# A change to a kernel

A Trainium2 kernel in raw Bass. Each change is traced through the code before it is run; then its result is given, and at the end why.

## The inputs

From the reference program:

~~~python
kernel_name = 'mk_cond_resid_d1_seqx_r8_198ce9'
_drawn_inputs = setup_inputs
def setup_inputs(seed: int=0):
    np.random.seed(seed)
    _w = jnp.asarray
    def _rec_inputs():
        import jax
        import jax.numpy as jnp
        _rk = jax.random.key(seed)
        x = 7.22e-05 + 1 * jax.random.normal(jax.random.fold_in(_rk, 1), (32, 128, 128), jnp.float32)
        _lenS = 128 - jax.random.randint(jax.random.fold_in(_rk, 7), (32,), 0, max(1, 128 // 4) + 1, jnp.int32)
        _lenS2 = 128 - jax.random.randint(jax.random.fold_in(_rk, 8), (32,), 0, max(1, 128 // 4) + 1, jnp.int32)
        cond_8 = -0.104238 + 1.01173 * jax.random.normal(jax.random.fold_in(_rk, 11), (32, 8), jnp.float32)
        return (x, cond_8)
    x, cond_8 = _rec_inputs()
    def _L0_cond_setup():
        import jax, jax.numpy as jnp
        import numpy as np
        TOP_K = 2
        NUM_MOE_LAYERS = 12
        def _gemma_mlp(x, gate_w, up_w, down_w):
            g = jnp.einsum('bsh,hi->bsi', x, gate_w)
            u = jnp.einsum('bsh,hi->bsi', x, up_w)
            return jnp.einsum('bsi,ih->bsh', jax.nn.gelu(g, approximate=True) * u, down_w)
        key = jax.random.key(seed)
        ks = jax.random.split(key, 8)
        B, S, H, I, E = (32, 32, 128, 512, 8)
        std = 0.02
        return {'x': jax.random.normal(ks[0], (B, S, H), jnp.float32), 'router_logits': jax.random.normal(ks[1], (B, E), jnp.float32), 'skill_gate': jax.random.normal(ks[2], (E, H, I), jnp.float32) * std, 'skill_up': jax.random.normal(ks[3], (E, H, I), jnp.float32) * std, 'skill_down': jax.random.normal(ks[4], (E, I, H), jnp.float32) * std, 'shared_gate': jax.random.normal(ks[5], (H, I), jnp.float32) * std, 'shared_up': jax.random.normal(ks[6], (H, I), jnp.float32) * std, 'shared_down': jax.random.normal(ks[7], (I, H), jnp.float32) * std}
    _L0_cond_all = _L0_cond_setup()
    _L0_cond_in = {k: v for k, v in _L0_cond_all.items() if k in ('skill_gate', 'skill_up', 'skill_down', 'shared_gate', 'shared_up', 'shared_down')}
    del _L0_cond_all
    return {'x': x, 'cond_8': cond_8, 'L0_cond_skill_gate': _L0_cond_in['skill_gate'], 'L0_cond_skill_up': _L0_cond_in['skill_up'], 'L0_cond_skill_down': _L0_cond_in['skill_down'], 'L0_cond_shared_gate': _L0_cond_in['shared_gate'], 'L0_cond_shared_up': _L0_cond_in['shared_up'], 'L0_cond_shared_down': _L0_cond_in['shared_down']}
def setup_inputs(seed=0):
    import zlib
    import numpy as np
    out = dict(_drawn_inputs(seed))
    spreads = {}
    factors = {'cond_8': 7.115,
     'L0_cond_skill_gate': 6.409,
     'L0_cond_skill_up': 6.323,
     'L0_cond_skill_down': 6.326,
     'L0_cond_shared_gate': 4.734,
     'L0_cond_shared_up': 4.652,
     'L0_cond_shared_down': 4.649}
    for name, (base, spread) in spreads.items():
        noise = np.random.default_rng([zlib.crc32(name.encode()), seed]).standard_normal(out[name].shape)
        drawn = base * np.exp(spread * noise) if base else spread * noise
        out[name] = jnp.asarray(drawn.astype(out[name].dtype))
    for name, factor in factors.items():
        out[name] = (out[name] * factor).astype(out[name].dtype)
    return out
~~~

## The kernel

This version passes the check below. Parts that the changes do not touch are left out, as marked.

~~~python
from contextlib import ExitStack
import concourse.bass as bass
from concourse import mybir
ALU = mybir.AluOpType
ACT = mybir.ActivationFunctionType
AX = mybir.AxisListType
F32 = mybir.dt.float32
F16 = mybir.dt.float16
BF16 = mybir.dt.bfloat16
I32 = mybir.dt.int32
U32 = mybir.dt.uint32
P = 128
TOP_K = 2
# ... lines 14 to 18 left out
HIDDEN_SHIFT = float(2.0 ** -43)
NORM_FLOOR = float(2.0 ** -40)
def build(nc, xT, cond, skills, shared, outT):
    B, E = cond.shape
    H = xT.shape[0]
    S = xT.shape[1] // B
    W = shared.shape[1]
    I = W // 3
    C = I // P
    GR = 512 // S
    G = B // GR
    GN = GR * S
    assert H == P and S == P and I == GN and C == 4 and G == 8 and E == 8
    GATE, UP, DOWN = 0, 1, 2
    SH = G * C
    SK = B * TOP_K
    STEPS = SH + SK
    LAG = 6
    NH = LAG + 1
    N32 = 4
    NG = 3
    ctx = ExitStack()
    with ctx:
        def sb(name, shape, dt):
            return ctx.enter_context(nc.sbuf_tensor(name, shape, dt))
        def ps(name, shape, dt=F32):
            return ctx.enter_context(nc.psum_tensor(name, shape, dt))
        def sem(name):
            return ctx.enter_context(nc.semaphore(name))
        xT32 = sb("xT32", [P, B * S], F32)
        x2 = sb("x2", [P, B, 2, S], F16)
        wsh32 = sb("wsh32", [P, W], F32)
        wsh = sb("wsh", [P, 3, 2, I], F16)
        wsk32 = sb("wsk32", [P, 3 * E * I], F32)
        wsk = sb("wsk", [P, 3 * 2 * E * I], F16)
        gel = sb("gel", [P, NG, GN], F32)
        h32 = sb("h32", [P, N32, GN], F32)
        h2 = sb("h2", [P, NH, C, 2, S], F16)
        zeros = sb("zeros", [P, GN], BF16)
        ones = sb("ones", [P, P], BF16)
        ident = sb("ident", [P, P], F32)
        diag = sb("diag", [P, 4, P], BF16)
        DC, GC, UC, XC, KC = 0, 1, 2, 3, 3 + G
        NS = 6 + G
        n_all = sb("n_all", [P, NS], F32)
        e_bits = sb("e_bits", [P, NS], U32)
        s_bits = sb("s_bits", [P, NS], I32)
        i_bits = sb("i_bits", [P, NS], I32)
        sc = s_bits[:, :].bitcast(F32)
        inv = i_bits[:, :].bitcast(F32)
        sh_gate = sb("sh_gate", [P, G], F32)
        sh_factor = sb("sh_factor", [P, G], F32)
        sh_inv = sb("sh_inv", [P, G], F32)
        sk_gate = sb("sk_gate", [P, G], F32)
        sk_factor = sb("sk_factor", [P, B, TOP_K], F32)
        sk_inv = sb("sk_inv", [P, G], F32)
        tmp_g = sb("tmp_g", [P, 2, G], F32)
        tmp_k = sb("tmp_k", [P, 3, G], F32)
        logits = sb("logits", [B, E], F32)
        neg_max = sb("neg_max", [B, 1], F32)
        expv = sb("expv", [B, E], F32)
        expsum = sb("expsum", [B, 1], F32)
        rsum = sb("rsum", [B, 1], F32)
        probs = sb("probs", [B, E], F32)
        top_v = sb("top_v", [B, 8], F32)
        top_i = sb("top_i", [B, 8], U32)
        pair = sb("pair", [B, 1], F32)
        rpair = sb("rpair", [B, 1], F32)
        w_raw = sb("w_raw", [B, TOP_K], F32)
        w_live = sb("w_live", [B, TOP_K], F32)
        route = sb("route", [B, 2 * TOP_K], F32)
        warm = sb("warm", [B, 2], F32)
        ones32 = sb("ones32", [B, P], F32)
        spread = sb("spread", [B, B, 2 * TOP_K], F32)
        wexp = sb("wexp", [P, B, TOP_K], F32)
        PER_WORD = 2 * GR
        digit = sb("digit", [1, G, PER_WORD], F32)
        digits = sb("digits", [1, G, PER_WORD], F32)
        words_f = sb("words_f", [1, G], F32)
        words = sb("words", [1, G], I32)
        g_ps = [ps(f"g_ps{k}", [P, GN]) for k in range(2)]
        u_ps = [ps(f"u_ps{k}", [P, GN]) for k in range(2)]
# ... lines 101 to 107 stand in the diff
        zeroed = sem("zeroed")
        consts = sem("consts")
        r_negmax = sem("r_negmax")
        r_exp = sem("r_exp")
        r_step = sem("r_step")
        r_spread = sem("r_spread")
        r_routed = sem("r_routed")
        r_wexp = sem("r_wexp")
        r_words = sem("r_words")
        gram_ok = sem("gram_ok")
        diag_ok = sem("diag_ok")
        norm_ok = sem("norm_ok")
        n_red = sem("n_red")
        s_step = sem("s_step")
        scaled = sem("scaled")
        t_step = sem("t_step")
        tab_sh = sem("tab_sh")
        tab_inv = sem("tab_inv")
        tab_sk = sem("tab_sk")
        x_hi_ok = sem("x_hi_ok")
        x_lo_ok = sem("x_lo_ok")
        sh_hi_ok = sem("sh_hi_ok")
        sh_lo_ok = sem("sh_lo_ok")
        sk_hi_ok = sem("sk_hi_ok")
        sk_lo_ok = sem("sk_lo_ok")
        g_ready = sem("g_ready")
        u_ready = sem("u_ready")
# ... lines 135 to 140 stand in the diff
        group_added = sem("group_added")
        row_added = sem("row_added")
        stored = sem("stored")
# ... lines 144 to 157 stand in the diff
            return xT32[:, j * GN:(j + 1) * GN].rearrange("p (r s) -> p r s", r=GR)
        def piece_of(n):
            kind, g = divmod(n, E // EG)
            w = EG * I
            a = (kind * E // EG + g) * w
            hi, lo = ((2 * kind + part) * E * I + g * w for part in range(2))
            return kind, wsk32[:, a:a + w], wsk[:, hi:hi + w], wsk[:, lo:lo + w]
        def high_bits(ap):
            return ap.bitcast(BF16).rearrange("p (n two) -> p n two", two=2)[:, :, 1]
        def hidden_hi(t):
            return h2[:, t % NH, :, 0, :]
        def hidden_lo(t):
            return h2[:, t % NH, :, 1, :]
        def hidden_full(t):
            return h32[:, t % N32, :].rearrange("p (c s) -> p c s", c=C)
        block = ctx.enter_context(nc.Block())
        @block.sync
        def _(sp):
# ... lines 176 to 183 stand in the diff
                sp.wait_ge(row_added, GR * (j + 1))
                sp.dma_start(outT[:, j * GN:(j + 1) * GN], xT32[:, j * GN:(j + 1) * GN]).then_inc(stored, 16)
            for a, b in ((B - GR, B - 1), (B - 1, B)):
                sp.wait_ge(row_added, b)
                sp.dma_start(outT[:, a * S:b * S], xT32[:, a * S:b * S]).then_inc(stored, 16)
            sp.wait_ge(stored, 16 * (G + 1))
        @block.gpsimd
        def _(pool):
            nc.gpsimd.memset(zeros[:, :], 0.0).then_inc(zeros_ok, 1)
            nc.gpsimd.memset(ones32[:, :], 1.0).then_inc(consts, 1)
            nc.gpsimd.memset(ones[:, :], 1.0).then_inc(consts, 1)
            nc.gpsimd.memset(ident[:, :], 0.0).then_inc(zeroed, 1)
            pool.wait_ge(zeroed, 1)
            nc.gpsimd.affine_select(out=ident[:, :], in_=ident[:, :], compare_op=ALU.not_equal, fill=1.0, base=0,
                                    pattern=[[-1, P]], channel_multiplier=1).then_inc(consts, 1)
# ... lines 199 to 214 stand in the diff
            act.wait_ge(cond_in, 16)
            nc.scalar.activation(expv[:, :], logits[:, :], ACT.Exp, bias=neg_max[:, 0:1],
                                 accum_out=expsum[:, :]).then_inc(r_exp, 1)
            nc.scalar.activation(warm[:, 1:2], ones32[:, 0:1], ACT.Gelu_apprx_tanh)
            def shared_high(q):
                col = (GC, UC, DC)[q]
                nc.scalar.activation(wsh[:, q, 0, :], wsh32[:, q * I:(q + 1) * I], ACT.Copy,
                                     scale=sc[:, col:col + 1]).then_inc(sh_hi_ok, 1)
            def gelu(t):
                act.wait_ge(g_ready, t + 1)
# ... lines 225 to 231 stand in the diff
                                     scale=scale).then_inc(gelu_ok, 1)
            def cast(t):
                act.wait_ge(h_ok, t + 1)
                nc.scalar.copy(hidden_hi(t), hidden_full(t)).then_inc(hi_ok, 1)
            def x_high(j):
                act.wait_ge(scaled, (FIRST if j == 0 else X_NEXT if j < XA else X_REST) + 1)
                nc.scalar.activation(x_part(j, 0), x_full(j), ACT.Copy, scale=sc[:, XC + j:XC + j + 1]).then_inc(x_hi_ok, 1)
            def skill_high(n):
                kind, w, hi, _ = piece_of(n)
                act.wait_ge(scaled, K_GATE + kind + 1)
# ... lines 242 to 260 stand in the diff
                if t in PIECES:
                    skill_high(PIECES[t])
            cast(STEPS - 1)
        @block.vector
        def _(dve):
            def mask(n):
                a, b = COLS[n]
                dve.wait_ge(gram_ok, n + 1)
                nc.vector.scalar_tensor_tensor(
                    out=diag[:, 0:b - a, :], in0=n_ps[0][:, 0:(b - a) * P].rearrange("p (k i) -> p k i", i=P),
                    scalar=NORM_FLOOR, in1=ident[:, :].unsqueeze(1).broadcast_to([P, b - a, P]),
                    op0=ALU.add, op1=ALU.mult).then_inc(diag_ok, 1)
            def scales(n):
                a, b = COLS[n]
                dve.wait_ge(norm_ok, n + 1)
                nc.vector.tensor_reduce(n_all[:, a:b], n_ps[1][:, 0:(b - a) * P].rearrange("p (k i) -> p k i", i=P),
                                        AX.X, ALU.max).then_inc(n_red, 1)
                dve.wait_ge(n_red, n + 1)
                nc.vector.tensor_scalar(e_bits[:, a:b], n_all[:, a:b].bitcast(U32), 1, EXP_MASK,
                                        ALU.logical_shift_right, ALU.bitwise_and).then_inc(s_step, 1)
                dve.wait_ge(s_step, n + 1)
                nc.vector.tensor_scalar(i_bits[:, a:b], e_bits[:, a:b], 1.0, INV_FIELD * ONE_EXP, ALU.mult, ALU.add)
# ... lines 283 to 290 stand in the diff
                kind, w, hi, lo = piece_of(n)
# ... lines 292 to 311 stand in the diff
                                        ALU.mult, ALU.mult).then_inc(tab_sh, 1)
                dve.wait_ge(tab_sh, n)
# ... lines 314 to 322 stand in the diff
                nc.vector.tensor_scalar(tmp_k[:, 0, :], ix, inv[:, KC + 1:KC + 2], 1.0 / HIDDEN_SHIFT,
# ... lines 324 to 330 stand in the diff
                                        wexp[:, :, :].rearrange("p (j r) k -> p j (r k)", r=GR), ALU.mult)
                nc.vector.scalar_tensor_tensor(out=sk_inv[:, :], in0=tmp_k[:, 0, :], scalar=inv[:, KC + 2:KC + 3],
                                               in1=sk_gate[:, :], op0=ALU.mult, op1=ALU.mult).then_inc(tab_sk, 1)
                dve.wait_ge(tab_sk, 1)
# ... lines 335 to 358 stand in the diff
                dve.wait_ge(r_exp, 1)
                nc.vector.reciprocal(rsum[:, :], expsum[:, :]).then_inc(r_step, 1)
                dve.wait_ge(r_step, 1)
                nc.vector.tensor_scalar(probs[:, :], expv[:, :], rsum[:, 0:1], None, ALU.mult).then_inc(r_step, 1)
                dve.wait_ge(r_step, 2)
                nc.vector.max(top_v[:, :], probs[:, :]).then_inc(r_step, 1)
                dve.wait_ge(r_step, 3)
                nc.vector.max_index(top_i[:, :], top_v[:, :], probs[:, :]).then_inc(r_step, 1)
                nc.vector.tensor_tensor(pair[:, :], top_v[:, 0:1], top_v[:, 1:2], ALU.add).then_inc(r_step, 1)
            def routing_weights():
                dve.wait_ge(r_step, 5)
                nc.vector.tensor_copy(route[:, TOP_K:], top_i[:, 0:TOP_K]).then_inc(r_step, 1)
                nc.vector.reciprocal(rpair[:, :], pair[:, :]).then_inc(r_step, 1)
                dve.wait_ge(r_step, 7)
                nc.vector.tensor_scalar(w_raw[:, :], top_v[:, 0:TOP_K], rpair[:, 0:1], None, ALU.mult).then_inc(r_step, 1)
                dve.wait_ge(r_step, 8)
                nc.vector.tensor_scalar(w_live[:, :], w_raw[:, :], 1.0 / NUM_MOE_LAYERS, None, ALU.mult).then_inc(r_step, 1)
                dve.wait_ge(r_step, 9)
                nc.vector.scalar_tensor_tensor(out=route[:, 0:TOP_K], in0=w_raw[:, :], scalar=1.0 - 1.0 / NUM_MOE_LAYERS,
                                               in1=w_live[:, :], op0=ALU.mult, op1=ALU.add).then_inc(r_step, 1)
                dve.wait_ge(r_step, 10)
                for q in range(2 * TOP_K):
                    nc.vector.tensor_scalar(spread[:, :, q], ident[0:B, 0:B], route[:, q:q + 1], None, ALU.mult).then_inc(r_spread, 1)
            def routed_tables():
                routed = n_ps[1][:, P:P + 2 * TOP_K * B].rearrange("p (b q) -> p b q", b=B)
                dve.wait_ge(r_routed, 1)
                nc.vector.tensor_copy(wexp[:, :, :], routed[:, :, 0:TOP_K]).then_inc(r_wexp, 1)
                nc.vector.tensor_tensor(digits[:, :, :].rearrange("p j (r k) -> p (j r) k", k=TOP_K), routed[0:1, :, TOP_K:],
                                        digit[:, :, :].rearrange("p j (r k) -> p (j r) k", k=TOP_K), ALU.mult).then_inc(r_words, 1)
                dve.wait_ge(r_words, 1)
                nc.vector.tensor_reduce(words_f[:, :], digits[:, :, :], AX.X, ALU.add).then_inc(r_words, 1)
                dve.wait_ge(r_words, 2)
                nc.vector.tensor_copy(words[:, :], words_f[:, :]).then_inc(r_words, 1)
            dve.wait_ge(cond_in, 16)
            nc.vector.tensor_reduce(neg_max[:, :], logits[:, :], AX.X, ALU.max, negate=True).then_inc(r_negmax, 1)
# ... lines 394 to 412 stand in the diff
                    if n == X_NEXT:
                        shared_tables(1, XA, 2)
                    if n == X_REST:
                        shared_tables(XA, G, 3)
                        inverse_table()
                if t == ROUTE_AT + 1:
# ... lines 419 to 429 stand in the diff
            for b in range((STEPS - SH - LAG - 1) // TOP_K, B):
                add_row(b)
        @block.tensor
        def _(pe):
            def keep_warm(n):
                for _ in range(n):
                    nc.tensor.matmul(g_ps[1][:, :], zeros[:, 0:P], zeros[:, :], start=True, stop=True)
            def gram(out, src, start):
                n = src.shape[1] // P
                for i in range(n):
                    block_ap = high_bits(src[:, i * P:(i + 1) * P])
                    last = nc.tensor.matmul(out, block_ap, block_ap, start=(start and i == 0), stop=(i == n - 1),
                                            skip_group_check=True)
                return last
            def spread_norms(n):
                a, b = COLS[n]
                pe.wait_ge(diag_ok, n + 1)
                nc.tensor.matmul(n_ps[1][:, 0:(b - a) * P], ones[:, :], diag[:, 0:b - a, :].rearrange("p k i -> p (k i)"),
                                 start=True, stop=True).then_inc(norm_ok, 1)
            def gate_up_first(c, q):
# ... lines 450 to 459 stand in the diff
                    w_hi, w_lo = (wsh[:, q, part, c * P:(c + 1) * P] for part in range(2))
                    pe.wait_ge(gelu_ok if q == GATE else h_ok, t - 1)
# ... lines 462 to 480 stand in the diff
                if c == C - 1:
                    last.then_inc(group_done, 1)
            def weights(e512, kind, part, c):
                return wsk[:, bass.ds(e512 + ((2 * kind + part) * E * I + c * P), P)]
            def half_skill(t, kind, e512):
                b = (t - SH) // TOP_K
                xh, xl = x2[:, b, 0, :], x2[:, b, 1, :]
                w_hi, w_lo = ([weights(e512, kind, part, c) for c in range(C)] for part in range(2))
                for ap in w_hi + w_lo:
                    pe.lower_ap(ap, for_matmul_weights=True)
                pe.wait_ge(gelu_ok if kind == GATE else h_ok, t - 1)
                for c in range(C):
                    cols = (g_ps, u_ps)[kind][t % 2][:, c * S:(c + 1) * S]
                    nc.tensor.matmul(cols, w_hi[c], xh, start=True, stop=False)
                    nc.tensor.matmul(cols, w_hi[c], xl, start=False, stop=False)
                    last = nc.tensor.matmul(cols, w_lo[c], xh, start=False, stop=True)
                last.then_inc((g_ready, u_ready)[kind], 1)
            def down_skill(t, e512):
                b, k = divmod(t - SH, TOP_K)
                out = o_ps[b % 2][:, 0:S]
                w_hi, w_lo = ([weights(e512, DOWN, part, c) for c in range(C)] for part in range(2))
                for ap in w_hi + w_lo:
                    pe.lower_ap(ap, for_matmul_weights=True)
                if k == 0 and b >= 2:
# ... lines 505 to 511 stand in the diff
                    nc.tensor.matmul(out, w_hi[c], lo, start=False, stop=False)
                    last = nc.tensor.matmul(out, w_lo[c], hi, start=False, stop=(k == TOP_K - 1 and c == C - 1))
                if k == TOP_K - 1:
                    last.then_inc(row_done, 1)
# ... lines 516 to 548 stand in the diff
                        if n == 0:
                            pe.wait_ge(sk_in[kind], 16)
                            pe.wait_ge(diag_ok, K_GATE + kind)
                        a = (kind * E + 2 * n) * I
                        for half in range(2):
                            last = gram(n_ps[0][:, 0:P], wsk32[:, a + half * I:a + (half + 1) * I], n == 0 and half == 0)
                        if n == 3:
                            last.then_inc(gram_ok, 1)
                if t == ROUTE_AT:
                    pe.wait_ge(r_spread, 2 * TOP_K)
# ... lines 559 to 566 stand in the diff
                skip_runtime_bounds_check_because="eight numbers of 0 to E - 1, three bits each")
            def shifted(t):
                n, m = divmod(t - SH, PER_WORD)
                s = word[n] >> (3 * m)
                pe.lower_val(s)
                return s
            def masked(s):
                e = s & (E - 1)
                pe.lower_val(e)
                return e
            def columns(e):
                a = e * I
                pe.lower_val(a)
                return a
            e512 = {SH: columns(masked(shifted(SH)))}
# ... lines 582 to 587 stand in the diff
                    ahead = shifted(t + 1)
                half_skill(t, GATE, e512[t])
                if more:
                    ahead = masked(ahead)
                half_skill(t, UP, e512[t])
                if more:
                    e512[t + 1] = columns(ahead)
                if t - LAG < SH:
                    down_shared(t - LAG)
                else:
                    if t - LAG == SH:
                        pe.wait_ge(sk_lo_ok, 3 * E // EG)
                    down_skill(t - LAG, e512[t - LAG])
            for t in range(STEPS - LAG, STEPS):
                down_skill(t, e512[t])
def kernel(x, cond_8, L0_cond_skill_gate, L0_cond_skill_up, L0_cond_skill_down, L0_cond_shared_gate,
           L0_cond_shared_up, L0_cond_shared_down):
    import numpy as np
    import concourse.bacc as bacc
    from concourse.bass_utils import run_bass_kernel_spmd
    x, cond = np.asarray(x), np.ascontiguousarray(cond_8)
    sg, su, sd = np.asarray(L0_cond_skill_gate), np.asarray(L0_cond_skill_up), np.asarray(L0_cond_skill_down)
    hg, hu, hd = np.asarray(L0_cond_shared_gate), np.asarray(L0_cond_shared_up), np.asarray(L0_cond_shared_down)
    B, S, H = x.shape
    E, _, I = sg.shape
    C = I // 128
    xT = np.ascontiguousarray(x.transpose(2, 0, 1).reshape(H, B * S))
    skills = np.ascontiguousarray(np.concatenate(
        [sg.transpose(1, 0, 2).reshape(128, -1), su.transpose(1, 0, 2).reshape(128, -1),
         sd.reshape(E, C, 128, H).transpose(2, 0, 1, 3).reshape(128, -1)], axis=1))
    shared = np.ascontiguousarray(np.concatenate([hg, hu, hd.reshape(C, 128, H).transpose(1, 0, 2).reshape(128, C * H)], axis=1))
    arrays = {"xT": xT, "cond": cond, "skills": skills, "shared": shared}
    nc = bacc.Bacc("TRN2", target_bir_lowering=False, num_devices=1)
    aps = {n: nc.dram_tensor(n, a.shape, mybir.dt.from_np(a.dtype), kind="ExternalInput").ap() for n, a in arrays.items()}
    outT = nc.dram_tensor("outT", xT.shape, F32, kind="ExternalOutput").ap()
    build(nc, aps["xT"], aps["cond"], aps["skills"], aps["shared"], outT)
    got = run_bass_kernel_spmd(nc, [arrays], core_ids=[0]).results[0]["outT"]
    return np.ascontiguousarray(got.reshape(H, B, S).transpose(1, 2, 0))
~~~

## The check

Each version is built for the chip and then run in the instruction-level simulator with its race detector on. The run must end, and the outputs must be finite and agree with the reference within bounds. A version can fail by a data race, a semaphore race, a deadlock, NaN or inf, wrong values, a read of memory that it has not written, or a refusal by the build. The simulator fills memory that was never written with NaN and refuses most reads of bytes that still belong to an earlier tile.

## Change 1, to the kernel above

~~~diff
--- before.py
+++ after.py
@@ -101,7 +101,7 @@
         o_ps = [ps(f"o_ps{k}", [P, GN]) for k in range(2)]
         n_ps = [ps(f"n_ps{k}", [P, GN]) for k in range(2)]
         cond_in = sem("cond_in")
-        x_in = [sem(f"x_in{n}") for n in range(3)]
+        x_in = [sem(f"x_in{n}") for n in range(4)]
         sh_in = [sem(f"sh_in{q}") for q in range(3)]
         sk_in = [sem(f"sk_in{q}") for q in range(3)]
         zeros_ok = sem("zeros_ok")
@@ -135,6 +135,7 @@
         gelu_ok = sem("gelu_ok")
         h_ok = sem("h_ok")
         hi_ok = sem("hi_ok")
+        first_down = sem("first_down")
         lo_ok = sem("lo_ok")
         group_done = sem("group_done")
         row_done = sem("row_done")
@@ -144,14 +145,20 @@
         FIRST, X_NEXT, X_REST, K_GATE, K_UP, K_DOWN = range(6)
         XA = 4
         COLS = [(DC, XC + 1), (XC + 1, XC + XA), (XC + XA, XC + G), (KC, KC + 1), (KC + 1, KC + 2), (KC + 2, KC + 3)]
-        GRAM_AT = {1: X_NEXT, 3: X_REST}
-        K_STEPS = [5, 10, 15]
-        MASK_AT = {1: X_NEXT, 4: X_REST, 9: K_GATE, 14: K_UP, 19: K_DOWN}
-        SPREAD_AT = {2: X_NEXT, 5: X_REST, 10: K_GATE, 15: K_UP, 20: K_DOWN}
+        def group(t):
+            return (t // C + G - 1) % G
+        GRAM_AT = {2: X_NEXT, 4: X_REST}
+        K_STEPS = [5, 9, 13]
+        MASK_AT = {1: FIRST, 2: X_NEXT, 4: X_REST, 8: K_GATE, 12: K_UP, 16: K_DOWN}
+        SPREAD_AT = {3: X_NEXT, 5: X_REST, 9: K_GATE, 13: K_UP, 17: K_DOWN}
         ROUTE_AT = 7
-        X_AT = {2: 1, 3: 2, 4: 3, 5: 0, 6: 4, 7: 5, 8: 6, 9: 7}
+        X_AT = {4: 1, 7: 2, 10: 3, 13: 4, 15: 5, 17: 6, 35: 7}
         EG = 2
         PIECES = {12 + 2 * n: n for n in range(3 * E // EG)}
+        def lag(t):
+            return 3 if t < 12 else 4 if t < 18 else 5 if t < 24 else LAG
+        def down_of(t):
+            return t - lag(t)
         def x_part(j, part):
             return x2[:, j * GR:(j + 1) * GR, part, :]
         def x_full(j):
@@ -176,8 +183,8 @@
             sp.dma_start(logits[:, :], cond).then_inc(cond_in, 16)
             for q in (GATE, UP, DOWN):
                 sp.dma_start(wsh32[:, q * I:(q + 1) * I], shared[:, q * I:(q + 1) * I]).then_inc(sh_in[q], 16)
-            sp.dma_start(xT32[:, GN:XA * GN], xT[:, GN:XA * GN]).then_inc(x_in[1], 16)
-            sp.dma_start(xT32[:, XA * GN:], xT[:, XA * GN:]).then_inc(x_in[2], 16)
+            for n, (a, b) in enumerate(((0, 1), (1, XA), (XA, G - 1))):
+                sp.dma_start(xT32[:, a * GN:b * GN], xT[:, a * GN:b * GN]).then_inc(x_in[1 + n], 16)
             for q in (GATE, UP, DOWN):
                 sp.dma_start(wsk32[:, q * E * I:(q + 1) * E * I], skills[:, q * E * I:(q + 1) * E * I]).then_inc(sk_in[q], 16)
             for j in range(G - 1):
@@ -199,16 +206,16 @@
             for m in range(PER_WORD):
                 last = nc.gpsimd.memset(digit[:, :, m], float(8 ** m))
             last.then_inc(consts, 1)
-            for t in range(STEPS):
-                pool.wait_ge(hi_ok, t + 1)
+            for t in range(C, STEPS):
+                pool.wait_ge(hi_ok, t - C + 1)
                 if t in X_AT:
-                    pool.wait_ge(x_lo_ok, list(X_AT).index(t) + 1)
+                    pool.wait_ge(x_lo_ok, X_AT[t] + 1)
                 if t in PIECES:
                     pool.wait_ge(sk_lo_ok, PIECES[t] + 1)
                 nc.gpsimd.tensor_tensor(hidden_lo(t), hidden_full(t), hidden_hi(t), ALU.subtract).then_inc(lo_ok, 1)
         @block.scalar
         def _(act):
-            act.dma_start(xT32[:, 0:GN], xT[:, 0:GN]).then_inc(x_in[0], 16)
+            act.dma_start(xT32[:, (G - 1) * GN:], xT[:, (G - 1) * GN:]).then_inc(x_in[0], 16)
             act.wait_ge(consts, 1)
             nc.scalar.activation(warm[:, 0:1], ones32[:, 0:1], ACT.Exp)
             act.wait_ge(r_negmax, 1)
@@ -225,7 +232,7 @@
                 if t < C:
                     scale = 1.0
                 elif t < SH:
-                    scale = sh_gate[:, t // C:t // C + 1]
+                    scale = sh_gate[:, group(t):group(t) + 1]
                 else:
                     scale = sk_gate[:, (t - SH) // 8:(t - SH) // 8 + 1]
                 nc.scalar.activation(gel[:, t % NG, :], g_ps[t % 2][:, :], ACT.Gelu_apprx_tanh,
@@ -242,19 +249,22 @@
                 nc.scalar.activation(hi, w, ACT.Copy, scale=sc[:, KC + kind:KC + kind + 1]).then_inc(sk_hi_ok, 1)
             for t in range(STEPS):
                 if t == C:
+                    act.wait_ge(tab_sh, 1)
+                if t == 2 * C:
                     act.wait_ge(tab_sh, 2)
-                if t == XA * C:
+                if t == (XA + 1) * C:
                     act.wait_ge(tab_sh, 3)
                 if t == SH:
                     act.wait_ge(tab_sk, 1)
                 gelu(t)
-                if t == 0:
+                if t == 2:
                     act.wait_ge(scaled, FIRST + 1)
                     shared_high(GATE)
+                    x_high(0)
                     shared_high(UP)
-                if t == 1:
+                if t == 4:
                     shared_high(DOWN)
-                if t >= 1:
+                if t > C:
                     cast(t - 1)
                 if t in X_AT:
                     x_high(X_AT[t])
@@ -283,8 +293,8 @@
                 nc.vector.tensor_scalar(s_bits[:, a:b], e_bits[:, a:b], -1.0, SCALE_FIELD * ONE_EXP,
                                         ALU.mult, ALU.add).then_inc(scaled, 1)
                 dve.wait_ge(scaled, n + 1)
-            def x_low(j, n):
-                dve.wait_ge(x_hi_ok, n + 1)
+            def x_low(j):
+                dve.wait_ge(x_hi_ok, j + 1)
                 nc.vector.scalar_tensor_tensor(out=x_part(j, 1), in0=x_full(j), scalar=sc[:, XC + j:XC + j + 1],
                                                in1=x_part(j, 0), op0=ALU.mult, op1=ALU.subtract).then_inc(x_lo_ok, 1)
             def skill_low(n):
@@ -292,20 +302,12 @@
                 dve.wait_ge(sk_hi_ok, n + 1)
                 nc.vector.scalar_tensor_tensor(out=lo, in0=w, scalar=sc[:, KC + kind:KC + kind + 1], in1=hi,
                                                op0=ALU.mult, op1=ALU.subtract).then_inc(sk_lo_ok, 1)
-            def shared_low(q):
+            def shared_low(q, n):
                 col = (GC, UC, DC)[q]
-                dve.wait_ge(sh_hi_ok, q + 1)
+                dve.wait_ge(sh_hi_ok, n)
                 nc.vector.scalar_tensor_tensor(out=wsh[:, q, 1, :], in0=wsh32[:, q * I:(q + 1) * I],
                                                scalar=sc[:, col:col + 1], in1=wsh[:, q, 0, :],
                                                op0=ALU.mult, op1=ALU.subtract).then_inc(sh_lo_ok, 1)
-            def first_tables():
-                nc.vector.tensor_scalar(tmp_g[:, 0, 0:1], sc[:, XC:XC + 1], HIDDEN_SHIFT, sc[:, GC:GC + 1],
-                                        ALU.mult, ALU.mult).then_inc(t_step, 1)
-                nc.vector.tensor_scalar(sh_gate[:, 0:1], inv[:, XC:XC + 1], inv[:, GC:GC + 1], None, ALU.mult)
-                dve.wait_ge(t_step, 1)
-                nc.vector.tensor_scalar(sh_factor[:, 0:1], tmp_g[:, 0, 0:1], sc[:, XC:XC + 1], sc[:, UC:UC + 1],
-                                        ALU.mult, ALU.mult).then_inc(tab_sh, 1)
-                dve.wait_ge(tab_sh, 1)
             def shared_tables(a, b, n):
                 nc.vector.tensor_scalar(sh_gate[:, a:b], inv[:, XC + a:XC + b], inv[:, GC:GC + 1], None, ALU.mult)
                 nc.vector.tensor_scalar(sh_factor[:, a:b], sc[:, XC + a:XC + b], HIDDEN_SHIFT, sc[:, GC:GC + 1],
@@ -314,9 +316,9 @@
             def inverse_table():
                 nc.vector.tensor_scalar(tmp_g[:, 0, :], inv[:, XC:XC + G], inv[:, UC:UC + 1], 1.0 / HIDDEN_SHIFT,
                                         ALU.mult, ALU.mult).then_inc(t_step, 1)
+                dve.wait_ge(t_step, 1)
+                nc.vector.tensor_scalar(tmp_g[:, 1, :], tmp_g[:, 0, :], inv[:, DC:DC + 1], None, ALU.mult).then_inc(t_step, 1)
                 dve.wait_ge(t_step, 2)
-                nc.vector.tensor_scalar(tmp_g[:, 1, :], tmp_g[:, 0, :], inv[:, DC:DC + 1], None, ALU.mult).then_inc(t_step, 1)
-                dve.wait_ge(t_step, 3)
                 nc.vector.tensor_tensor(sh_inv[:, :], tmp_g[:, 1, :], sh_gate[:, :], ALU.mult).then_inc(tab_inv, 1)
             def skill_tables():
                 ix, sx = inv[:, XC:XC + G], sc[:, XC:XC + G]
@@ -324,7 +326,7 @@
                                         ALU.mult, ALU.mult).then_inc(t_step, 1)
                 nc.vector.tensor_scalar(tmp_k[:, 1, :], sx, HIDDEN_SHIFT, sc[:, KC:KC + 1], ALU.mult, ALU.mult).then_inc(t_step, 1)
                 nc.vector.tensor_scalar(sk_gate[:, :], ix, inv[:, KC:KC + 1], None, ALU.mult).then_inc(t_step, 1)
-                dve.wait_ge(t_step, 6)
+                dve.wait_ge(t_step, 5)
                 dve.wait_ge(r_wexp, 1)
                 nc.vector.tensor_tensor(sk_factor[:, :, :].rearrange("p (j r) k -> p j (r k)", r=GR),
                                         tmp_k[:, 1, :].unsqueeze(2).broadcast_to([P, G, GR * TOP_K]),
@@ -335,24 +337,34 @@
             def hidden(t):
                 dve.wait_ge(gelu_ok, t + 1)
                 dve.wait_ge(u_ready, t + 1)
-                if t >= N32:
-                    dve.wait_ge(lo_ok, t - N32 + 1)
+                if t < C:
+                    nc.vector.tensor_tensor(h32[:, t % N32, :], gel[:, t % NG, :], u_ps[t % 2][:, :], ALU.mult).then_inc(h_ok, 1)
+                    return
+                if t - N32 < C:
+                    dve.wait_ge(first_down, t - N32 + 1)
+                else:
+                    dve.wait_ge(lo_ok, t - N32 - C + 1)
                 if t < SH:
-                    factor = sh_factor[:, t // C:t // C + 1]
+                    factor = sh_factor[:, group(t):group(t) + 1]
                 else:
                     b, k = divmod(t - SH, TOP_K)
                     factor = sk_factor[:, b, k:k + 1]
                 nc.vector.scalar_tensor_tensor(out=h32[:, t % N32, :], in0=gel[:, t % NG, :], scalar=factor,
                                                in1=u_ps[t % 2][:, :], op0=ALU.mult, op1=ALU.mult).then_inc(h_ok, 1)
-            def add_group(j):
+            def add_group(n):
+                j = group(n * C)
                 cols = xT32[:, j * GN:(j + 1) * GN]
-                dve.wait_ge(group_done, j + 1)
-                nc.vector.scalar_tensor_tensor(out=cols, in0=o_ps[j % 2][:, :], scalar=sh_inv[:, j:j + 1], in1=cols,
+                if n == 0:
+                    dve.wait_ge(first_down, C)
+                else:
+                    dve.wait_ge(group_done, n)
+                scale = 1.0 if n == 0 else sh_inv[:, j:j + 1]
+                nc.vector.scalar_tensor_tensor(out=cols, in0=o_ps[n % 2][:, :], scalar=scale, in1=cols,
                                                op0=ALU.mult, op1=ALU.add).then_inc(group_added, 1)
             def add_row(b):
                 cols = xT32[:, b * S:(b + 1) * S]
                 dve.wait_ge(row_done, b + 1)
-                dve.wait_ge(group_added, b // GR + 1)
+                dve.wait_ge(group_added, 1 + (b // GR + 1) % G)
                 nc.vector.scalar_tensor_tensor(out=cols, in0=o_ps[b % 2][:, 0:S], scalar=sk_inv[:, b // GR:b // GR + 1],
                                                in1=cols, op0=ALU.mult, op1=ALU.add).then_inc(row_added, 1)
             def probabilities():
@@ -394,19 +406,23 @@
             dve.wait_ge(consts, 4)
             probabilities()
             routing_weights()
-            mask(FIRST)
-            scales(FIRST)
-            first_tables()
             for t in range(STEPS):
                 hidden(t)
                 if t - 1 in X_AT:
-                    x_low(X_AT[t - 1], list(X_AT).index(t - 1))
+                    x_low(X_AT[t - 1])
                 if t - 1 in PIECES:
                     skill_low(PIECES[t - 1])
-                if t < 3:
-                    shared_low((GATE, UP, DOWN)[t])
                 if t in MASK_AT:
                     mask(MASK_AT[t])
+                if t == 1:
+                    scales(FIRST)
+                    shared_tables(0, 1, 1)
+                if t == 2:
+                    shared_low(GATE, 1)
+                    x_low(0)
+                    shared_low(UP, 2)
+                if t == C:
+                    shared_low(DOWN, 3)
                 if t in SPREAD_AT:
                     n = SPREAD_AT[t]
                     scales(n)
@@ -419,11 +435,11 @@
                     routed_tables()
                 if t == 22:
                     skill_tables()
-                j, c = divmod(t - LAG - 1, C)
-                if c == C - 1 and 0 <= j < G:
-                    if j == 0:
-                        dve.wait_ge(tab_inv, 1)
-                    add_group(j)
+                if t == C + 1:
+                    add_group(0)
+                n, c = divmod(down_of(t - 1), C)
+                if c == C - 1 and 1 <= n < G and down_of(t - 1) != down_of(t - 2):
+                    add_group(n)
                 b, k = divmod(t - SH - LAG - 1, TOP_K)
                 if k == TOP_K - 1 and b >= 0:
                     add_row(b)
@@ -450,10 +466,14 @@
                 out = (g_ps, u_ps)[q][c % 2][:, :]
                 if c >= 2:
                     pe.wait_ge(gelu_ok if q == GATE else h_ok, c - 1)
-                nc.tensor.matmul(out, wsh32[:, q * I + c * P:q * I + (c + 1) * P], xT32[:, 0:GN],
+                nc.tensor.matmul(out, wsh32[:, q * I + c * P:q * I + (c + 1) * P], xT32[:, (G - 1) * GN:],
                                  start=True, stop=True).then_inc((g_ready, u_ready)[q], 1)
+            def down_first(c):
+                pe.wait_ge(h_ok, c + 1)
+                nc.tensor.matmul(o_ps[0][:, :], wsh32[:, DOWN * I + c * P:DOWN * I + (c + 1) * P],
+                                 h32[:, c % N32, :], start=(c == 0), stop=(c == C - 1)).then_inc(first_down, 1)
             def gate_up_shared(t):
-                j, c = divmod(t, C)
+                j, c = group(t), t % C
                 xh, xl = x_part(j, 0), x_part(j, 1)
                 for q, out_ps, done in ((GATE, g_ps, g_ready), (UP, u_ps, u_ready)):
                     out = out_ps[t % 2][:, :].rearrange("p (r s) -> p r s", r=GR)
@@ -462,19 +482,19 @@
                     if t == C:
                         pe.wait_ge(sh_lo_ok, q + 1)
                     if c == 0 and q == GATE:
-                        pe.wait_ge(x_lo_ok, list(X_AT.values()).index(j) + 1)
+                        pe.wait_ge(x_lo_ok, j + 1)
                     nc.tensor.matmul(out, w_hi, xh, start=True, stop=False)
                     nc.tensor.matmul(out, w_hi, xl, start=False, stop=False)
                     nc.tensor.matmul(out, w_lo, xh, start=False, stop=True).then_inc(done, 1)
             def down_shared(t):
-                j, c = divmod(t, C)
-                out = o_ps[j % 2][:, :].rearrange("p (r s) -> p r s", r=GR)
+                n, c = divmod(t, C)
+                out = o_ps[n % 2][:, :].rearrange("p (r s) -> p r s", r=GR)
                 w_hi, w_lo = (wsh[:, DOWN, part, c * P:(c + 1) * P] for part in range(2))
-                if t == 0:
+                if t == C:
                     pe.wait_ge(sh_lo_ok, DOWN + 1)
-                if c == 0 and j >= 2:
-                    pe.wait_ge(group_added, j - 1)
-                pe.wait_ge(lo_ok, t + 1)
+                if c == 0 and n >= 2:
+                    pe.wait_ge(group_added, n - 1)
+                pe.wait_ge(lo_ok, t - C + 1)
                 nc.tensor.matmul(out, w_hi, hidden_hi(t), start=(c == 0), stop=False)
                 nc.tensor.matmul(out, w_hi, hidden_lo(t), start=False, stop=False)
                 last = nc.tensor.matmul(out, w_lo, hidden_hi(t), start=False, stop=(c == C - 1))
@@ -505,7 +525,7 @@
                     pe.wait_ge(row_added, b - 1)
                 if k == 0 and b < 2:
                     pe.wait_ge(group_added, G - 1 + b)
-                pe.wait_ge(lo_ok, t + 1)
+                pe.wait_ge(lo_ok, t - C + 1)
                 for c in range(C):
                     hi, lo = h2[:, t % NH, c, 0, :], h2[:, t % NH, c, 1, :]
                     nc.tensor.matmul(out, w_hi[c], hi, start=(k == 0 and c == 0), stop=False)
@@ -516,33 +536,43 @@
             pe.wait_ge(zeros_ok, 1)
             keep_warm(8)
             pe.wait_ge(x_in[0], 16)
-            gram(n_ps[0][:, 3 * P:4 * P], xT32[:, 0:GN], True)
             pe.wait_ge(sh_in[GATE], 16)
-            gram(n_ps[0][:, P:2 * P], wsh32[:, 0:I], False)
             gate_up_first(0, GATE)
+            gram(n_ps[0][:, P:2 * P], wsh32[:, 0:I], True)
             pe.wait_ge(sh_in[UP], 16)
+            gate_up_first(0, UP)
             gram(n_ps[0][:, 2 * P:3 * P], wsh32[:, I:2 * I], False)
+            gate_up_first(1, GATE)
             pe.wait_ge(sh_in[DOWN], 16)
-            gram(n_ps[0][:, 0:P], wsh32[:, 2 * I:3 * I], False).then_inc(gram_ok, 1)
-            gate_up_first(0, UP)
+            gram(n_ps[0][:, 0:P], wsh32[:, 2 * I:3 * I], False)
+            pe.wait_ge(x_in[1], 16)
+            gram(n_ps[0][:, 3 * P:4 * P], xT32[:, 0:GN], False).then_inc(gram_ok, 1)
+            gate_up_first(1, UP)
+            gate_up_first(2, GATE)
             pe.wait_ge(consts, 2)
             spread_norms(FIRST)
-            for t in range(SH):
+            gate_up_first(2, UP)
+            down_first(0)
+            for t in range(2, SH):
                 if t >= C:
                     gate_up_shared(t)
-                elif t >= 1:
+                elif t == C - 1:
                     gate_up_first(t, GATE)
                     gate_up_first(t, UP)
+                    down_first(1)
+                    down_first(2)
                 if t in SPREAD_AT:
                     spread_norms(SPREAD_AT[t])
                 if t in GRAM_AT:
                     n = GRAM_AT[t]
                     first, end = (1, XA) if n == X_NEXT else (XA, G)
-                    pe.wait_ge(x_in[n], 16)
+                    pe.wait_ge(x_in[1 + n], 16)
                     pe.wait_ge(diag_ok, n)
                     for j in range(first, end):
                         last = gram(n_ps[0][:, (j - first) * P:(j - first + 1) * P], xT32[:, j * GN:(j + 1) * GN], j == first)
                     last.then_inc(gram_ok, 1)
+                if t == C - 1:
+                    down_first(C - 1)
                 for kind in range(3):
                     n = t - K_STEPS[kind]
                     if 0 <= n < 4:
@@ -559,8 +589,8 @@
                     pe.wait_ge(n_red, X_REST + 1)
                     nc.tensor.matmul(n_ps[1][:, P:P + 2 * TOP_K * B], ones32[:, :], spread[:, :, :].rearrange("p b q -> p (b q)"),
                                      start=True, stop=True).then_inc(r_routed, 1)
-                if t >= LAG:
-                    down_shared(t - LAG)
+                if down_of(t) >= C and down_of(t) != down_of(t - 1):
+                    down_shared(down_of(t))
             pe.wait_ge(r_words, 3)
             _, word = nc.values_load_multi_w_load_instructions(
                 words[0:1, :], engines=[pe.engine], min_val=0, max_val=8 ** PER_WORD - 1,
@@ -582,6 +612,8 @@
             for t in range(SH, STEPS):
                 if t == SH:
                     pe.wait_ge(sk_lo_ok, 2 * E // EG)
+                    pe.wait_ge(x_lo_ok, G - 1)
+                if t == STEPS - GR * TOP_K:
                     pe.wait_ge(x_lo_ok, G)
                 more = t + 1 < STEPS
                 if more:
~~~

### Trace

1. Hunks in order.
   - `x_in` grows to four semaphores, and `first_down` is new.
   - `group(t)`, the step maps, `X_AT`, `lag` and `down_of` are new or altered.
   - DMA: group 7 of xT32 loads on the scalar queue, the rest in three pieces.
   - Pool starts at t = 4, with `lo_ok` offset by C.
   - Scalar: `tab_sh` waits, `shared_high` and `x_high` placement, casts from t = 4.
   - Vector: `first_tables` goes, `t_step` is renumbered, `hidden` has an unscaled branch for t < 4, `add_group(n)` uses `group`, and the `tab_inv` wait goes.
   - PE: fp32 `down_first` into o_ps[0]; prelude, grams and down schedule are reordered; the `x_lo_ok` wait is split.

2. Group order. `group(0..3)` = 7, `group(4..7)` = 0, `group(28..31)` = 6. `gate_up_first` reads `xT32[:, (G - 1) * GN:]` after `pe.wait_ge(x_in[0], 16)`, and that DMA now carries group 7. Group 0 is first read by the gram after `x_in[1]`. `x_in[1 + n]` gives 2 and 3 for X_NEXT and X_REST, matching pieces 1..3 and 4..6. Every loaded byte is waited for.

3. Can the prelude deadlock? PE issues gate/up 0, gate 1, the grams and up 1, then gate 2 needs `gelu_ok` 1. Scalar supplies it from `g_ready` 1. `spread_norms(FIRST)` needs `diag_ok` 1, which DVE gives at t = 1 after hidden(1), whose inputs are already issued. DVE t = 2 then masks X_NEXT, and PE issues that gram at t = 2 after `diag_ok` 1. `shared_low(GATE, 1)` and `x_low(0)` need scalar's t = 2 work, which needs `scaled` 1. PE at t = 4 needs `sh_lo_ok` 1, 2 and `x_lo_ok` 1, all from DVE t = 2. No cycle.

4. Grams in n_ps[0]: GATE starts the bank at P:2P, and the others use start=False on clean columns. The Trainium skill's PSUM page says a matmul without the first flag overwrites where the bit is clear, so each later column block begins correctly. The layout DC, GC, UC, XC matches `COLS[0]`.

5. h32 slots. hidden(0..3) fills slots 0..3; hidden(4) waits `first_down` 1, hidden(7) waits 4, hidden(8) waits `lo_ok` 1, the subtract for t = 4. The cast of t = 4 precedes that through `hi_ok`. The pool's last wait is `hi_ok` 92 at t = 95, and casts 4..95 number 92. These counts agree.

6. Down schedule: `down_of` gives 4 at t = 7, 8 at 11 and 12, 13 at 17 and 18, 18 at 23 and 24, 25 at 31. Repeats are skipped and t = 32 takes 26, so nothing is lost. The seven h2 slots suffice at lag 6 or less. Bank o_ps[0] returns at n = 2, where PE waits `group_added` 1, the increment of `add_group(0)`. `add_row` for b = 0 waits 2, for b = 24 waits 8, and for b = 28 waits 1, matching the rotated order.

7. The `tab_inv` wait has gone. Does `add_group(1)` read `sh_inv` too soon? `inverse_table` runs in DVE t = 5; `add_group(1)` runs at t = 11 after `group_done` 1, which rests on h32 up to t = 7, written by later DVE instructions whose `h_ok` was waited on by scalar. Many instructions and a semaphore chain lie between. `t_step` counts 1, 2, then 5 also agree.

8. Skill pieces: K_GATE finishes its scales at t = 9, K_UP at 13, K_DOWN at 17, ahead of pieces at 12, 20 and 28. `X_AT` supplies group 1 at 4, needed by PE at t = 8, and group 6 at 17, needed at 28. Neither arrives late by wait, and the pool's `x_lo_ok` waits count 2, 3, 4 and so on correctly.

9. n_ps[1] around routing. DVE t = 8 now runs `mask(K_GATE)` before `routed_tables()`, which reads `n_ps[1][:, P:...]`. PE at t = 9 calls `spread_norms(K_GATE)`, which waits `diag_ok` 4, given by that mask, and writes n_ps[1][0:P]. Its gate/up waits are `gelu_ok` and `h_ok` 8, from step 7. No printed wait puts the routed read before this write. Bytes are disjoint but the bank is one. The skill's PSUM page says two engines in one bank and quadrant at once collide. PE first has `down_shared(5)` and step 9's six shared matmuls to run, so actual overlap depends on timing. This is a possible bank conflict.

10. xT32 group 7: who writes it, and who reads it afterwards? At DVE t = 5 `add_group(0)` has j = `group(0)` = 7 and writes `out=cols`, that is x + shared output, into xT32[:, 7 * GN:]. The gram of group 7 ran at PE t = 4 and hidden(5) waits `u_ready` 6, so the gram is safe. But `X_AT` holds `35: 7`: scalar runs `x_high(7)` at t = 35 on `x_full(7)`, which is `xT32[:, j * GN:(j + 1) * GN]`, and DVE runs `x_low(7)` at t = 36 on the same bytes. Is any copy of the original x kept? x2 for group 7 is written only there, so no.

11. The earlier version finished the split of group 7 at t = 9 and of group 0 at t = 5, and first added at t = 10, so skills always saw x itself. Now `half_skill` at t = 88..95, rows 28..31, multiplies skill weights with x + shared(x). The semaphores order this firmly: PE waits `group_added` 1 at t = 11, long before `g_ready` 36 releases scalar's `x_high(7)`. So it is no data race, and it happens on every schedule.

12. Size of the error: shared weights have a deviation near 0.094 over 128 inputs, so gate and up are near 1 per element, and a down sum over 512 terms of weight 0.093 is also of order one. The skill input for four of the 32 rows thus changes by an amount comparable with x. It stays finite unless the scale leaves almost no fp16 headroom, whose constant is not printed.

13. Forecast: group 7's skill input is certain to be wrong, giving finite wrong rows 28..31. The n_ps[1] bank sharing in step 9 is the lesser, schedule-dependent candidate and would show as a race if met. Wrong values is the expected failure.

Verdict before the run: it gives wrong values (chance of passing: 5 in 100).

### Result

The version failed with a data race.

~~~text
PsumBankConflict: PSUM bank conflict (core 0): PE WRITE(n_ps1) and the earlier DVE READ(n_ps1) both use PSUM bank 7, partitions 0-31, and nothing orders them: the earlier instruction is DVE instruction #58 and engine PE is only synchronized with DVE instructions through #56.
Prior Instruction I-857 : DVE TensorTensor out=[dt.float32@digits_set:[[64, 1], [1, 64]]] in=[dt.float32@n_ps1_set+130:[[512, 1], [4, 32], [1, 2]], dt.float32@digit_set:[[64, 1], [1, 64]]] op=AluOpType.mult  update:S[r_words]++1
Current Instruction I-1580 :  PE Matmult wait:S[diag_ok]>=4 out=[dt.float32@n_ps1_set:[[512, 128], [1, 128]]] in=[dt.bfloat16@diag_set:[[512, 128], [1, 128]], dt.bfloat16@ones_set:[[128, 128], [1, 128]]] start_tensor_calc=True stop_tensor_calc=True tile_size=(128, 128) tile_position=(0, 0)  update:S[norm_ok]++1
~~~

## Trying a fix

Step 9 found it: DVE #58, the `digits` read, follows #56, the `mask(K_GATE)` that PE's `diag_ok>=4` counts. PE needs `r_words` 1 before `spread_norms(K_GATE)`. Steps 10 and 11 hold too: splits must finish by scalar t = 10, and `add_group(0)` must follow `x_low(7)`.

~~~diff
--- before.py
+++ after.py
@@ -153,5 +153,5 @@
         SPREAD_AT = {3: X_NEXT, 5: X_REST, 9: K_GATE, 13: K_UP, 17: K_DOWN}
         ROUTE_AT = 7
-        X_AT = {4: 1, 7: 2, 10: 3, 13: 4, 15: 5, 17: 6, 35: 7}
+        X_AT = {4: 1, 5: 2, 6: 3, 7: 4, 8: 5, 9: 6, 10: 7}
         EG = 2
         PIECES = {12 + 2 * n: n for n in range(3 * E // EG)}
@@ -436,5 +436,5 @@
                 if t == 22:
                     skill_tables()
-                if t == C + 1:
+                if t == 11:
                     add_group(0)
                 n, c = divmod(down_of(t - 1), C)
@@ -459,4 +459,6 @@
                 return last
             def spread_norms(n):
+                if n == K_GATE:
+                    pe.wait_ge(r_words, 1)
                 a, b = COLS[n]
                 pe.wait_ge(diag_ok, n + 1)
~~~

`r_words` 1 comes from DVE #58, and PE's t = 7 matmul already allows it, so no cycle forms. DVE t = 11 runs `x_low(7)`, then `add_group(0)`, then `add_group(1)`. PE needs `group_added` 1 only at `down_shared(8)`, after issuing gate and up 11, which `hidden(11)` needs. The in-order `x_hi_ok` and `x_lo_ok` counts stay valid. The remaining risk is another hidden ordering fault in the new prelude or in the dropped `tab_inv` wait. Chance of passing: 85 in 100.

The patched version passed the check.

The run confirms that `r_words` 1 orders the routed reads before the K_GATE spread, with no deadlock; it was not run on a chip. PE's t = 7 matmul alone does not allow #58: #58 also stands behind #56, which needs `gram_ok` 4 from PE t = 8. That too is issued ahead of the new wait, so no cycle forms. By the code the group 7 edits cure the overwrite, though no run tested them alone. They give up the spread-out splits. Of groups 3 to 7, "splits must finish by scalar t = 10" holds by itself for group 7 only: the others are bound by the in-order counts kept here.

## Why change 1 failed

By the rule of the check, and of the Trainium skill's PSUM page, accesses by two engines to one bank and quadrant need an order, even on disjoint columns. Before the change K_GATE was masked at t = 9, after `routed_tables()` at t = 8, so the mask's own increment covered the reads.

On a chip a collision would need true overlap. PE has `down_shared(5)` and six matmuls ahead of the write, so it is possible but not assured (not run).

The trace in hindsight. Step 9 found the exact pair and said "No printed wait puts the routed read before this write", then called it "a possible bank conflict" because "actual overlap depends on timing". Step 13 ranked it below the wrong values. The unchecked assumption was that a race needs overlap in time. The missing wait was decisive, and it arises at PE t = 9, long before outputs are compared.

The fault of steps 10 to 12 is supported by the code, though no run showed it by itself: `35: 7` splits group 7 after `add_group(0)` at `t == C + 1` has overwritten it. The patched version does not have it: with `10: 7`, `x_low(7)` runs in DVE t = 11, ahead of `add_group(0)` in the same step.

Step 11 has a slip: in the earlier version the low halves came one step later, group 7 at t = 10 and group 0 at t = 6. `x_low` still preceded the add at t = 10, so its conclusion stands.

To carry over. When a step map moves a PE write into a PSUM bank, or the instruction whose increment it waits on, check that some chain of waits puts the write after every earlier VectorE or ScalarE access to the same bank and quadrant, other columns included. Treat a missing order as a failure of this check rather than a matter of timing.
